# A change to a kernel

A Trainium2 kernel in raw Bass. Each change is traced through the code before it is run; then its result is given, and at the end why.

## The inputs

From the reference program:

~~~python
kernel_name = 'mk_prb_d1_jaxref_r8_52eec8'
~~~

The reference program's inputs, by name, type and shape:

~~~text
L0_attn_x: float32 [8, 1024, 128]
L0_attn_W_qkv: float32 [128, 384]
L0_attn_W_o: float32 [128, 128]
L0_ffn_centroids: float32 [8, 128]
L0_ffn_ln_g: float32 [8, 128]
L0_ffn_ln_b: float32 [8, 128]
L0_ffn_w1: float32 [8, 512, 128]
L0_ffn_b1: float32 [8, 512]
L0_ffn_w2: float32 [8, 128, 512]
L0_ffn_b2: float32 [8, 128]
~~~

## The kernel

This version passes the check below. Parts that the changes do not touch are left out, as marked.

~~~python
import concourse.bass as bass
from concourse import mybir
from contextlib import ExitStack
F32, BF16 = mybir.dt.float32, mybir.dt.bfloat16
I32, U32 = mybir.dt.int32, mybir.dt.uint32
ALU = mybir.AluOpType
ACT = mybir.ActivationFunctionType
AX = mybir.AxisListType.X
def reach(eng, sem, value):
    if value > 0:
        eng.wait_ge(sem, value)
def moe_attention_kernel(nc, x, w_qkv, w_o, centroids, ln_g, ln_b, w1, b1, w2, b2, out):
    B, L, D = x.shape
    E, F, _ = w1.shape
    P = 128
    H = 16
    DK = D // H
    NCH = L // P
    NT = B * NCH
    NTOK = B * L
    HALF = B // 2
    NQ = NT // HALF
    G = 4
    J = H // G
    FC = F // P
    NS = NT + E - 1
    ROW = D + 4
    RING = 8
    ROUNDS = (NS + RING - 1) // RING
    DEEP = 16
    EPS = 1e-5
    BATCH = G * HALF
    NB = NT // BATCH
    CH = 64
# ... lines 35 to 47 stand in the diff
    ctx = ExitStack()
    with ctx:
        def sb(name, shape, dt=F32):
            return ctx.enter_context(nc.sbuf_tensor(name, shape, dt))
        def sem(name):
            return ctx.enter_context(nc.semaphore(name))
        S = {}
        def s(name):
            if name not in S:
                S[name] = sem(name)
            return S[name]
        def bcast(v, axis, n):
            shape = list(v.shape)
            return v.unsqueeze(axis).to_broadcast(shape[:axis] + [n] + shape[axis:])
# ... lines 62 to 65 left out
        rows = sb("rows", [P, NT, ROW])
# ... lines 67 to 74 left out
        eps = sb("eps", [P, 1])
# ... lines 76 to 85 left out
        mv = sb("mv", [P, NT, 2])
        std = sb("std", [P, 2, B])
        rstd = sb("rstd", [P, NT])
# ... lines 89 to 109 left out
        w1raw = sb("w1raw", [P, RAW, FC, D])
        w2raw = sb("w2raw", [P, RAW, F])
# ... lines 112 to 120 stand in the diff
        ones_v = sb("ones_v", [P, P])
        notbefore = sb("notbefore", [P, P], BF16)
        onesb = sb("onesb", [P, P], BF16)
        desc = sb("desc", [P, E])
        iot_i = sb("iot_i", [P, NS], I32)
        iotk = sb("iotk", [P, NS])
        cnt = sb("cnt", [P, 2, E])
# ... lines 128 to 146 stand in the diff
        yb = room[:, 2 * F + DEEP * D:2 * F + DEEP * D + 2 * D].rearrange("p (a d) -> p a d", a=2)
        BANK = 512
        sc = ctx.enter_context(nc.psum_tensor("sc", [P, G * BANK], F32))
        SC = [sc[:, g * BANK:(g + 1) * BANK] for g in range(G)]
        banks = [ctx.enter_context(nc.psum_tensor(f"bank{i}", [P, BANK], F32)) for i in range(4)]
        FA, FB, Y = banks[0], banks[1], banks[2:4]
        def own_columns(up, par, c):
            v = vz[CH * up:CH * (up + 1), par, c, 0, 0, 0, 2 * DK * up:2 * DK * up + DK]
            return bass.AP(tensor=vz, offset=v.offset,
                           ap=[[2 * NC * HALF * G * PAIRS * SW, CH], [PAIRS * SW, HALF * G], [SW + DK, PAIRS], [1, DK]])
        def values_of(up, c):
# ... lines 158 to 163 stand in the diff
        def expert_registers(eng):
            return [eng.alloc_register(f"expert{j}") for j in range(RING + 4)]
        def load_experts(eng, regs, i):
            eng.load(regs, eid_i[0:1, RING * i:RING * i + RING + 4])
            return [eng.snap(r, min_val=0, max_val=E - 1) for r in regs]
        @block.sync
        def _(sp):
            def load_tokens(c):
                if c == 2:
                    sp.wait_ge(s("lnx_act"), 2)
                if c > 2:
                    sp.wait_ge(s("lnx_act"), c)
                    sp.wait_ge(s("lnx_pool"), 2 * (c - 2))
                if c >= 2:
                    sp.wait_ge(s("lnx_dve"), c)
                sp.dma_start(xin[:, c % 2, :, :], x_v[:, c, :, :]).then_inc(s(f"x_in{c + 1}"), 16)
# ... lines 180 to 184 left out
            def load_expert(e):
                reach(sp, s("w1_ps"), e - RAW + 1)
                reach(sp, s("w2_ps"), e - RAW + 1)
                reach(sp, s("b1_fold"), e - RAW + 1)
                sp.dma_start(w1raw[:, e % RAW, :, :], w1.rearrange("e (c p) d -> p e c d", p=P)[:, e, :, :])\
# ... lines 190 to 199 stand in the diff
            sp.dma_start(small[0:E * FC, :], b1.rearrange("e (c p) -> (e c) p", p=P)).then_inc(s("small_in"), 16)
            sp.dma_start(small[E * FC:E * FC + E, :], centroids).then_inc(s("small_in"), 16)
            sp.dma_start(small[E * FC + E:E * FC + 2 * E, :], ln_g).then_inc(s("small_in"), 16)
            sp.dma_start(small[E * FC + 2 * E:NSM, :], ln_b).then_inc(s("small_in"), 16)
            load_tokens(1)
            sp.dma_start(wo[:, :], w_o).then_inc(s("wo_in"), 16)
# ... lines 206 to 212 stand in the diff
                sp.dma_start(out_v[:, c, half * HALF:(half + 1) * HALF, :], res[:, half, :, :])\
                  .then_inc(s(f"attn_out{half}"), 16)
            for n in range(NQ - 1):
                if n + 3 < NCH:
                    load_tokens(n + 3)
# ... lines 218 to 225 stand in the diff
                    sp.dma_start(b2b[:, :, :], b2.partition_broadcast(P)).then_inc(s("b2_in"), 16)
                if 3 <= n < 3 + RAW:
# ... lines 228 to 245 stand in the diff
        def _(pool):
            pool.memset(ident[:, :], 0.0).then_inc(s("pool_c"), 1)
# ... lines 248 to 254 stand in the diff
            pool.affine_select(out=causal[:, :], in_=causal[:, :], compare_op=ALU.is_ge, fill=0.0, base=CH,
                               pattern=[[1, CH]], channel_multiplier=-1).then_inc(s("pool_m"), 1)
            hm = headmask[:, :].rearrange("p (h d) -> p h d", d=DK)
            pool.affine_select(out=hm, in_=hm, compare_op=ALU.is_ge, fill=0.0, base=0,
                               pattern=[[-DK, H], [0, DK]], channel_multiplier=1).then_inc(s("pool_m"), 1)
            pool.affine_select(out=ones_v[:, :], in_=ones_v[:, :], compare_op=ALU.is_ge, fill=0.0, base=-1,
                               pattern=[[1, P]], channel_multiplier=-1).then_inc(s("pool_m"), 1)
            pool.wait_ge(s("pool_m"), 2)
            pool.affine_select(out=hm, in_=hm, compare_op=ALU.is_ge, fill=0.0, base=DK - 1,
                               pattern=[[DK, H], [0, DK]], channel_multiplier=-1).then_inc(s("pool_m"), 1)
            pool.affine_select(out=causal[0:CH, :], in_=causal[0:CH, :], compare_op=ALU.is_ge, fill=0.0, base=0,
                               pattern=[[1, CH]], channel_multiplier=-1).then_inc(s("pool_m"), 1)
# ... lines 267 to 275 stand in the diff
            pool.wait_ge(s("vz_zero1"), NC)
            def ln_norm(st, tiles):
                c = STEPS[st][0]
                pool.wait_ge(s("rstd_ready"), st + 1)
                for b in tiles:
                    t = c * B + b
                    last = pool.tensor_scalar(rows[:, t, 0:D], xin[:, c % 2, b, :], mv[:, t, 0:1], rstd[:, t:t + 1],
                                              ALU.subtract, ALU.mult)
                last.then_inc(s("lnx_pool"), 1)
            def values_own(n):
                pool.wait_ge(s("v_sb"), n + 1)
                reach(pool, s("av_ps"), 2 * (n - 1))
                if n == 0:
                    pool.wait_ge(s("vz_zero0"), NC)
                reach(pool, s("pr_even"), min(2 * n, ROUTED))
                pool.tensor_copy(own_columns(0, n % 2, 0), values_of(0, 0))
                pool.tensor_copy(own_columns(1, n % 2, 1), values_of(1, 1)).then_inc(s("vz_own"), 1)
                pool.wait_ge(s("vz_own"), n + 1)
            def mask_scores(h):
                pool.wait_ge(s("se_sb"), h + 1)
# ... lines 296 to 308 stand in the diff
                pool.wait_ge(s("dsta_sb"), n + 1)
# ... lines 310 to 312 left out
                else:
                    pool.tensor_tensor(smid[:, :, :], state[:, half * HALF:(half + 1) * HALF, :], dstate[:, 0, :, :],
                                       ALU.add).then_inc(s("smid_ready"), 1)
            def state_end(n):
# ... lines 317 to 320 left out
                pool.tensor_tensor(state[:, half * HALF:(half + 1) * HALF, :], smid[:, :, :], dstate[:, 1, :, :],
                                   ALU.add).then_inc(s("state_ready"), 1)
            values_own(0)
            for h in range(ROUTED):
                n = h // 2
                mask_scores(h)
                if h % 2 == 0:
                    state_middle(n)
                    state_end(n)
                    if n + 1 < NCH:
                        ln_norm(n + 2, range(4))
# ... lines 332 to 339 stand in the diff
                a = k % DEEP
                pool.wait_ge(s("ye_ready"), k + 1)
                pool.indirect_dma_start(out_rows,
                                        bass.IndirectOffsetOnAxis(ap=xs[:, a, D + 2:D + 3].bitcast(U32), axis=0),
                                        ye[:, a, :], None, bounds_check=NTOK - 1, oob_is_err=False,
                                        compute_op=ALU.add).then_inc(s(f"out_done{a}"), 16)
# ... lines 346 to 348 left out
        def _(act):
# ... lines 350 to 368 left out
            def affT_copy(b):
                act.wait_ge(s("affT_ps"), b + 1)
                reach(act, s("aff_ps"), b)
                nc.scalar.activation(affT[:, :], Y[0][:, :], ACT.Copy).then_inc(s("affT_sb"), 1)
            def q_expand(n, j):
# ... lines 374 to 376 left out
                ins = nc.scalar.activation(qx[:, n % 2, :, j, :], FA[:, :].rearrange("p (i t) -> p i t", t=P), ACT.Copy,
                                           scale=gmask[:, j * DK:j * DK + 1])
                if j == J - 1:
                    ins.then_inc(s("qx_sb"), 1)
# ... lines 381 to 387 left out
            def k_root(n):
                act.wait_ge(s("kvar_ready"), n + 1)
# ... lines 390 to 395 stand in the diff
                nc.scalar.activation(pr[:, h % 2, 0, :], SC[0], ACT.Copy).then_inc(s("se_sb"), 1)
# ... lines 397 to 408 left out
            def small_copy():
                act.wait_ge(s("small_ps"), 1)
                nc.scalar.activation(smallT[:, 0:NSM], Y[1][:, 0:NSM], ACT.Copy).then_inc(s("small_sb"), 1)
# ... lines 412 to 419 left out
            def y_copy(n):
                act.wait_ge(s("av_ps"), 2 * n + 2)
                reach(act, s("out_ps"), n - 1)
                nc.scalar.activation(y[:, n % 2, :], Y[n % 2][:, :], ACT.Copy).then_inc(s("y_sb"), 1)
# ... lines 424 to 447 left out
            for h in range(NH):
# ... lines 449 to 453 left out
                if h % 2 == 0:
                    if more:
# ... lines 456 to 465 stand in the diff
                        kn_copy(n + 1)
# ... lines 467 to 472 stand in the diff
                        k_root(n + 1)
                        for j in range(1, J):
                            q_expand(n + 1, j)
                    if n < 8 and n % 2 == 1:
# ... lines 477 to 485 stand in the diff
                        values_own(n + 1)
# ... lines 487 to 498 left out
            def se_relu(k, e):
                act.wait_ge(s("h_ps"), k + 1)
                reach(act, s("d_ps"), k - 1)
                for c in range(FC):
# ... lines 503 to 508 stand in the diff
            y_copy(NQ - 1)
# ... lines 510 to 515 stand in the diff
                for a in range(min(RING, NS - RING * i)):
                    k = RING * i + a
# ... lines 518 to 523 stand in the diff
            def link(ins):
                chain[0] += 1
                ins.then_inc(s("dve_chain"), 1)
# ... lines 527 to 532 stand in the diff
                nc.vector.memset(desc[:, e:e + 1], float(E - e))
# ... lines 534 to 553 left out
            def ln_inverse(st):
                c, lo, hi = STEPS[st]
                dve.wait_ge(s("std_ready"), st + 1)
                nc.vector.reciprocal(rstd[:, c * B + lo:c * B + hi], std[:, c % 2, lo:hi]).then_inc(s("rstd_ready"), 1)
                dve.wait_ge(s("rstd_ready"), st + 1)
            def ln_shift(st):
                c, lo, hi = STEPS[st]
                nc.vector.scalar_tensor_tensor(out=nmr[:, c * B + lo:c * B + hi], in0=mv[:, c * B + lo:c * B + hi, 0],
                                               scalar=-1.0, in1=rstd[:, c * B + lo:c * B + hi], op0=ALU.mult,
                                               op1=ALU.mult).then_inc(s("nmr_ready"), 1)
            def ln_norm(st, tiles):
                c = STEPS[st][0]
                for b in tiles:
                    t = c * B + b
                    last = nc.vector.tensor_scalar(rows[:, t, 0:D], xin[:, c % 2, b, :], mv[:, t, 0:1], rstd[:, t:t + 1],
                                                   ALU.subtract, ALU.mult)
# ... lines 570 to 576 stand in the diff
            ln_shift(0)
# ... lines 578 to 584 left out
            nc.vector.tensor_tensor(wk, wk, bcast(tmp_nt[:, 0:H], 2, DK), ALU.subtract).then_inc(s("wqkv_ready"), 1)
# ... lines 586 to 598 left out
            def k_var(n):
                dve.wait_ge(s("sq_ready"), n + 1)
                nc.vector.tensor_reduce(out=kvar[:, :], in_=sq[:, :].rearrange("p (h d) -> p h d", d=DK), axis=AX,
                                        op=ALU.add).then_inc(s("kvar_ready"), 1)
            def k_rstd(n):
                dve.wait_ge(s("kstd_ready"), n + 1)
                nc.vector.reciprocal(krs[:, :], kstd[:, :]).then_inc(s("krs_ready"), 1)
            def v_scale(n, bank):
# ... lines 607 to 611 left out
                nc.vector.tensor_tensor(vp[:, :].rearrange("p (q d) -> p q d", d=DK),
                                        bank[:, :].rearrange("p (q d) -> p q d", d=DK), bcast(krs[:, :], 2, DK),
                                        ALU.mult).then_inc(s("v_sb"), 1)
            def score_mask(h):
                dve.wait_ge(s("sc_ps"), h + 1)
                reach(dve, s("av_ps"), h - 1)
                a = by_act(h)
                nc.vector.tensor_tensor(pr[:, h % 2, a:G, :].rearrange("p g (j t) -> p (g j) t", t=CH),
                                        sc[:, a * BANK:G * BANK].rearrange("p (j t) -> p j t", t=CH),
                                        bcast(causal[:, :], 1, (G - a) * PAIR * TW // CH), ALU.mult).then_inc(s("so_sb"), 1)
            def dstate_first(n):
                dve.wait_ge(s("ds_ps"), n + 1)
                reach(dve, s("smid_ready"), n)
                nc.vector.tensor_tensor(dstate[:, 0, :, :], Y[n % 2][:, 0:HALF * GW].rearrange("p (i k) -> p i k", k=GW),
                                        bcast(smask[:, :], 1, HALF), ALU.mult).then_inc(s("dsta_sb"), 1)
            def dstate_second(n):
                reach(dve, s("state_ready"), n)
                nc.vector.tensor_tensor(dstate[:, 1, :, :], FA[:, 0:HALF * GW].rearrange("p (i k) -> p i k", k=GW),
                                        bcast(smask[:, :], 1, HALF), ALU.mult).then_inc(s("dstb_sb"), 1)
            def state_steps(n):
# ... lines 632 to 634 left out
                nc.vector.tensor_tensor(smid[:, :, :], st, dstate[:, 0, :, :], ALU.add).then_inc(s("smid_ready"), 1)
# ... lines 636 to 638 left out
                nc.vector.tensor_tensor(st, smid[:, :, :], dstate[:, 1, :, :], ALU.add).then_inc(s("state_ready"), 1)
            def result(n):
# ... lines 641 to 643 left out
                nc.vector.tensor_tensor(res[:, half, :, :], Y[n % 2][:, :].rearrange("p (i d) -> p i d", d=D),
                                        res[:, half, :, :], ALU.add).then_inc(s("res_ready"), 1)
            def b1_fold(e):
# ... lines 647 to 653 left out
                nc.vector.tensor_tensor(b1T[:, e * FC:(e + 1) * FC], smallT[:, e * FC:(e + 1) * FC], fold[:, :],
                                        ALU.add).then_inc(s("b1_fold"), 1)
            def over_e(v):
                return bcast(v, 2, E)
            def over_t(v, n=NT):
                return bcast(v, 1, n)
            def aff_copy(b):
                dve.wait_ge(s("aff_ps"), b + 1)
                nc.vector.tensor_copy(aff[:, b * BATCH:(b + 1) * BATCH, :].rearrange("p (g i) e -> p i g e", g=G),
                                      Y[0][:, :].rearrange("p (i g r) -> p i g r", i=HALF, g=G)[:, :, :, 0:E])\
                    .then_inc(s("aff_sb"), 1)
# ... lines 665 to 674 stand in the diff
            def count(b):
                first = b * BATCH
                cur = ohb[:, first:first + BATCH, :]
                step = 1
                while step < BATCH:
                    last_step = 2 * step == BATCH
                    nxt = total[:, first:first + BATCH, :] if last_step else scan[:, 0 if step in (1, 4) else 1, :, :]
                    nc.vector.tensor_copy(nxt[:, 0:step, :], cur[:, 0:step, :])
                    ins = nc.vector.tensor_tensor(nxt[:, step:BATCH, :], cur[:, step:BATCH, :],
                                                  cur[:, 0:BATCH - step, :], ALU.add)
                    if last_step and b == 0:
                        ins.then_inc(s("counted"), 1)
                    else:
                        link(ins)
                    cur = nxt
                    step *= 2
                if b:
# ... lines 692 to 723 stand in the diff
                dve.wait_ge(s(f"se_in{a}"), 16 * (k // DEEP + 1))
                reach(dve, s("sex_ps"), k - 1)
                nc.vector.tensor_scalar(xss[:, k % 2, :], xs[:, a, 0:D], xs[:, a, D:D + 1], None, ALU.mult)\
                    .then_inc(s("xss_ready"), 1)
            def se_weights(k, e):
                reach(dve, s("d_ps"), k - 2)
                nc.vector.tensor_copy(ws[:, k % 3, :], wts[:, bass.ds(e * WE, WE)]).then_inc(s("ws_ready"), 1)
# ... lines 731 to 736 stand in the diff
                a = k % DEEP
                reach(dve, s(f"out_done{a}"), 16 * (k // DEEP))
                dve.wait_ge(s("yb_ready"), k + 1)
                dve.wait_ge(s("d_ps"), k + 1)
                nc.vector.scalar_tensor_tensor(out=ye[:, a, :], in0=banks[k % 2][:, 0:D],
                                               scalar=xs[:, a, D + 1:D + 2], in1=yb[:, k % 2, :], op0=ALU.mult,
                                               op1=ALU.add).then_inc(s("ye_ready"), 1)
# ... lines 744 to 752 left out
            nc.vector.tensor_copy(iotk[:, :], iot_i[:, :])
            nc.vector.tensor_copy(rows[:, :, D + 2].bitcast(I32), id_i[:, :])
            for h in range(NH):
                n = h // 2
                more = n + 1 < NQ
# ... lines 758 to 765 stand in the diff
                    if n >= LATE:
                        state_steps(n)
                    if norm:
                        ln_inverse(n + 2)
                        ln_shift(n + 2)
# ... lines 771 to 782 stand in the diff
                    if n >= 8:
                        b1_fold(n - 8)
                    if n == NQ - 1:
                        regs = expert_registers(dve)
                        dve.wait_ge(s("eid_ready"), 1)
# ... lines 788 to 792 left out
                else:
# ... lines 794 to 816 stand in the diff
            dve.wait_ge(s("sc_ps"), NH)
            dve.wait_ge(s("b2_in"), 16)
            se_scale(2)
            for i in range(ROUNDS):
# ... lines 821 to 833 left out
        def _(pe):
            mm = nc.tensor.matmul
# ... lines 836 to 840 left out
            def small_transpose():
                pe.wait_ge(s("small_in"), 64)
                nc.tensor.transpose(Y[1][:, 0:NSM], small[:, :], ident[0:NSM, 0:NSM]).then_inc(s("small_ps"), 1)
# ... lines 844 to 852 left out
            def affinities(b):
                n = 2 * b + 1
                pe.wait_ge(s("res_ready"), n)
# ... lines 856 to 922 left out
            def scores(h):
# ... lines 924 to 929 left out
                for b in range(PAIR):
                    i = h % 2 * PAIR + b
                    for c in range(NC):
                        tok = slice(i * P + CH * c, i * P + CH * (c + 1))
                        at = b * TW + c * PAIRS * CH
                        for up in range(2):
                            for g in range(G):
                                r = slice(SW * g, SW * (g + 1))
                                last = mm(SC[g][CH * up:CH * (up + 1), at:at + PAIRS * CH],
                                          kT[r, n % 2, tok], qx[r, n % 2, i, 2 * up:2 * up + 2, CH * c:CH * (c + 1)],
                                          start=True, stop=True)
                last.then_inc(s("sc_ps"), 1)
            def bank_y_free(n):
# ... lines 943 to 950 stand in the diff
                    pe.wait_ge(s("dsta_sb"), n + 1)
# ... lines 952 to 969 left out
            def products(h):
# ... lines 971 to 976 left out
                pe.wait_ge(s("pr_even"), min(h + 1, ROUTED))
# ... lines 978 to 989 left out
            def output(n):
                pe.wait_ge(s("y_sb"), n + 1)
# ... lines 992 to 997 stand in the diff
            pe.wait_ge(s("xT_sb"), 1)
# ... lines 999 to 1005 left out
            for h in range(NH):
# ... lines 1007 to 1010 left out
                if h % 2 == 0:
# ... lines 1012 to 1021 left out
                    if more:
# ... lines 1023 to 1039 stand in the diff
                        pe.wait_ge(s("qT_sb"), n + 2)
                    if norm:
# ... lines 1042 to 1049 left out
                        w2_transpose(n - 7)
                    if n < 8 and n % 2 == 1:
# ... lines 1052 to 1063 stand in the diff
                nc.tensor.transpose(SC[k % 2][:, 0:P], xss[:, k % 2, :], ident[:, :]).then_inc(s("sex_ps"), 1)
            def se_up(k):
# ... lines 1066 to 1079 left out
            pe.wait_ge(s("se_sb"), ROUTED)
            pe.wait_ge(s("so_sb"), NH)
# ... lines 1082 to 1098 left out
def kernel(**inputs):
# ... lines 1100 to 1109 left out
    args.append(nc.dram_tensor("out_dram", inputs["L0_attn_x"].shape, _mybir.dt.from_np(_np.dtype("float32")),
                               kind="ExternalOutput").ap())
# ... lines 1112 to 1114 left out
~~~

## The check

Each version is built for the chip and then run in the instruction-level simulator with its race detector on. The run must end, and the outputs must be finite and agree with the reference within bounds. A version can fail by a data race, a semaphore race, a deadlock, NaN or inf, wrong values, a read of memory that it has not written, or a refusal by the build. The simulator fills memory that was never written with NaN and refuses most reads of bytes that still belong to an earlier tile.

## Change 1, to the kernel above

~~~diff
--- before.py
+++ after.py
@@ -35,13 +35,15 @@
     NC = P // CH
     PAIRS = J // 2
     LATE = 9
+    RT = 72
+    assert RT >= NTOK // P + 1
     PAIR = 2
     NH = NT // PAIR
     ROUTED = LATE * HALF // PAIR
     STEPS = [(0, 0, B // 2), (0, B // 2, B)] + [(c, 0, B) for c in range(1, NCH)]
     RAW = 3
     x_v = x.rearrange("b (c p) d -> p c b d", p=P)
-    slots_d = nc.dram_tensor("slots_d", (NS * P, ROW), F32, kind="Internal").ap()
+    slots_d = nc.dram_tensor("slots_d", ((E * RT + 1) * P, ROW), F32, kind="Internal").ap()
     out_v = out.rearrange("b (c p) d -> p c b d", p=P)
     slots_v = slots_d.rearrange("(k p) r -> p k r", p=P)
     out_rows = out.rearrange("b l d -> (b l) d")
@@ -112,9 +114,9 @@
         affT = sb("affT", [P, HALF * P])
         aff = sb("aff", [P, NT, E])
         rt1 = sb("rt1", [P, BATCH, E])
+        rank = sb("rank", [P, BATCH, E])
         scan = sb("scan", [P, 2, BATCH, E], BF16)
         total = sb("total", [P, NT, E], BF16)
-        rank = sb("rank", [P, NT, E])
         wide = sb("wide", [P, NS * E])
         eidf = wide[:, :].rearrange("p (k e) -> p k e", e=E)
         ohb = sb("ohb", [P, NT, E], BF16)
@@ -128,19 +130,23 @@
         cnt_i = sb("cnt_i", [P, E], I32)
         before = sb("before", [P, E, E])
         ahead = sb("ahead", [P, E, E])
-        first = sb("first", [P, E], BF16)
+        base = sb("base", [P, E], BF16)
+        tail0_i = sb("tail0_i", [P, E], I32)
+        tail_i = sb("tail_i", [P, E], I32)
         fold = sb("fold", [P, FC])
         id_i = sb("id_i", [P, NT], I32)
-        mx = sb("mx", [P, NT])
         tmp_nt = sb("tmp_nt", [P, NT])
         tmp_nt2 = sb("tmp_nt2", [P, NT])
         top = sb("top", [P, NT])
         pos_i = sb("pos_i", [P, NT], I32)
         eid_i = sb("eid_i", [P, NS + RING], I32)
+        place = sb("place", [P, NS + 1])
+        place_i = sb("place_i", [P, NS + 1], I32)
         xs = rows[:, 0:DEEP, :]
-        empty = sb("empty", [P, RING, ROW])
+        empty = sb("empty", [P, ROW])
         xss = wide[:, 0:2 * D].rearrange("p (a d) -> p a d", a=2)
         xsT = wide[:, 2 * D:4 * D].rearrange("p (a d) -> p a d", a=2)
+        assert NS * E >= 4 * D
         room = qx[:, :, :, :, :].rearrange("p a i j t -> p (a i j t)")
         ht = room[:, 0:2 * F].rearrange("p (a f) -> p a f", a=2)
         ye = room[:, 2 * F:2 * F + DEEP * D].rearrange("p (k d) -> p k d", d=D)
@@ -158,6 +164,8 @@
             return vp[CH * c:CH * (c + 1), :].rearrange("p (q j d) -> p q j d", j=J, d=DK)[:, :, 2 * up:2 * up + 2, :]
         def by_act(h):
             return 1 if h < ROUTED else 0
+        def sent(h):
+            return min(NT, max(0, h - 6) + 2 * max(0, h - 14) + max(0, h - ROUTED))
         def out_early(n):
             return n % 2 == 1 and n < 9
         block = ctx.enter_context(nc.Block())
@@ -190,10 +198,15 @@
                   .then_inc(s(f"w_in{e % RAW}"), 16)
                 sp.dma_start(w2raw[:, e % RAW, :], w2.rearrange("e d f -> d e f")[:, e, :])\
                   .then_inc(s(f"w_in{e % RAW}"), 16)
-            def zero_slots(i):
-                rows_of = slots_d.rearrange("(p k) r -> p k r", p=P)
-                last = min(RING * (i + 1), NS)
-                sp.dma_start(rows_of[:, RING * i:last, :], empty[:, 0:last - RING * i, :]).then_inc(s("slots_zero"), 16)
+            def fill_tails():
+                sp.wait_ge(s("zero_ready"), 2)
+                sp.dma_start(slots_d[E * RT * P:(E * RT + 1) * P, :], empty[:, :]).then_inc(s("tails"), 16)
+                sp.wait_ge(s("tail_ready"), 1)
+                regs = [sp.alloc_register(f"tail{e}") for e in range(E)]
+                sp.load(regs, tail_i[0:1, 0:E])
+                for e in range(E):
+                    row = sp.snap(regs[e], min_val=0, max_val=((E - 1) * RT + RT - 1) * P)
+                    sp.dma_start(slots_d[bass.ds(row, P), :], empty[:, :]).then_inc(s("tails"), 16)
             for st, (c, lo, hi) in enumerate(STEPS[:2]):
                 sp.dma_start(xin[:, c, lo:hi, :], x_v[:, c, lo:hi, :]).then_inc(s(f"x_in{st}"), 16)
             sp.dma_start(wqkv[:, :], w_qkv).then_inc(s("wqkv_in"), 16)
@@ -206,7 +219,6 @@
             load_resid(0)
             load_resid(1)
             load_tokens(2)
-            sp.wait_ge(s("zero_ready"), 2)
             def store_quad(n):
                 c, half = n // 2, n % 2
                 sp.wait_ge(s("res_ready"), n + 1)
@@ -218,8 +230,6 @@
                 if n:
                     store_quad(n - 1)
                     load_resid(n + 1)
-                if RING * n < NS:
-                    zero_slots(n)
                 if n == 2:
                     sp.dma_start(lbb[:, :, :], ln_b.partition_broadcast(P)).then_inc(s("lb_in"), 16)
                 if n == 4:
@@ -228,18 +238,27 @@
                     load_expert(n - 3)
                 if n >= 9 and n - 9 + RAW < E:
                     load_expert(n - 9 + RAW)
+                if n == LATE + 1:
+                    fill_tails()
             store_quad(NQ - 2)
-            def load_slots(k):
-                a = k % DEEP
-                reach(sp, s(f"out_done{a}"), 16 * (k // DEEP))
-                sp.dma_start(xs[:, a, :], slots_v[:, k, :]).then_inc(s(f"se_in{a}"), 16)
+            tiles = [sp.alloc_register(f"tile{j}") for j in range(RING)]
+            def load_slots(i):
+                last = min(RING, NS - RING * i)
+                sp.load(tiles[0:last], place_i[0:1, RING * i:RING * i + last])
+                for j in range(last):
+                    k = RING * i + j
+                    a = k % DEEP
+                    tile = sp.snap(tiles[j], min_val=0, max_val=E * RT)
+                    reach(sp, s(f"out_done{a}"), 16 * (k // DEEP))
+                    sp.dma_start(xs[:, a, :], slots_v[:, bass.ds(tile, 1), :]).then_inc(s(f"se_in{a}"), 16)
+            sp.wait_ge(s("eid_ready"), 1)
+            sp.wait_ge(s("tails"), 16 * (E + 1))
             for a in range(2):
                 sp.wait_ge(s(f"scattered{a}"), 16 * NT // 2)
-            for k in range(RING):
-                load_slots(k)
+            load_slots(0)
             store_quad(NQ - 1)
-            for k in range(RING, NS):
-                load_slots(k)
+            for i in range(1, ROUNDS):
+                load_slots(i)
             for a in range(DEEP):
                 sp.wait_ge(s(f"out_done{a}"), 16 * ((NS - a + DEEP - 1) // DEEP))
         @block.gpsimd
@@ -248,7 +267,7 @@
             pool.memset(causal[:, :], 1.0).then_inc(s("pool_c"), 1)
             pool.memset(headmask[:, :], 1.0).then_inc(s("pool_c"), 1)
             pool.memset(ones_v[:, :], 1.0).then_inc(s("pool_c"), 1)
-            pool.memset(empty[:, :, :], 0.0).then_inc(s("zero_ready"), 1)
+            pool.memset(empty[:, :], 0.0).then_inc(s("zero_ready"), 1)
             pool.wait_ge(s("pool_c"), 4)
             pool.affine_select(out=ident[:, :], in_=ident[:, :], compare_op=ALU.not_equal, fill=1.0, base=0,
                                pattern=[[-1, P]], channel_multiplier=1).then_inc(s("ident_ready"), 1)
@@ -267,9 +286,10 @@
             pool.iota(iot_i[:, :], [[1, NS]], base=0, channel_multiplier=0).then_inc(s("pool_m"), 1)
             pool.iota(id_i[:, :].rearrange("p (c b) -> p c b", b=B), [[P, NCH], [L, B]], base=0,
                       channel_multiplier=1).then_inc(s("pool_m"), 1)
+            pool.iota(tail0_i[:, :], [[RT * P, E]], base=0, channel_multiplier=0).then_inc(s("pool_m"), 1)
             pool.wait_ge(s("zero_ready"), 1)
-            pool.memset(empty[:, :, D + 2].bitcast(I32), NTOK).then_inc(s("zero_ready"), 1)
-            pool.wait_ge(s("pool_m"), 7)
+            pool.memset(empty[:, D + 2:D + 3].bitcast(I32), NTOK).then_inc(s("zero_ready"), 1)
+            pool.wait_ge(s("pool_m"), 8)
             pool.wait_ge(s("lnx_dve"), 2)
             for c in range(NC):
                 pool.memset(vz[:, 1, c, :, :, :, :], 0.0).then_inc(s("vz_zero1"), 1)
@@ -296,13 +316,11 @@
                 pv = pr[:, h % 2, 0, :].rearrange("p (j t) -> p j t", t=CH)
                 pool.tensor_tensor(pv, pv, bcast(causal[:, :], 1, PAIR * TW // CH), ALU.mult).then_inc(s("pr_even"), 1)
             def scatter_rows(t):
-                if t == 0:
-                    pool.wait_ge(s("slots_zero"), 16 * ((NS + RING - 1) // RING))
-                    pool.wait_ge(s("route_done"), 1)
-                    pool.wait_ge(s("rows_done"), 1)
-                    pool.wait_ge(s("gate_ready"), 1)
+                if t % BATCH == 0:
+                    pool.wait_ge(s("route_done"), t // BATCH + 1)
+                    pool.wait_ge(s("rows_done"), t // BATCH + 1)
                 pool.indirect_dma_start(slots_d, bass.IndirectOffsetOnAxis(ap=pos_i[:, t:t + 1], axis=0),
-                                        rows[:, t, :], None, bounds_check=NS * P - 1, oob_is_err=False)\
+                                        rows[:, t, :], None, bounds_check=E * RT * P - 1, oob_is_err=False)\
                     .then_inc(s(f"scattered{t % 2}"), 16)
             def state_middle(n):
                 half = n % 2
@@ -332,8 +350,12 @@
                         ln_norm(n + 2, (4,))
                 elif n + 1 < LATE:
                     values_own(n + 1)
-            for t in range(NT):
-                scatter_rows(t)
+                for t in range(sent(h), sent(h + 1)):
+                    scatter_rows(t)
+            for h in range(ROUTED, NH):
+                pool.wait_ge(s("sc_ps"), h + 1)
+                for t in range(sent(h), sent(h + 1)):
+                    scatter_rows(t)
             for half in range(2):
                 pool.wait_ge(s(f"attn_out{half}"), 16 * NCH)
             def scatter_out(k):
@@ -390,6 +412,11 @@
                 reach(act, s("krs_ready"), n)
                 nc.scalar.activation(kstd[:, :], kvar[:, :], ACT.Sqrt, scale=1.0 / DK, bias=eps[:, 0:1])\
                     .then_inc(s("kstd_ready"), 1)
+            def second_root(b):
+                act.wait_ge(s("var2_ready"), b + 1)
+                tiles = slice(b * BATCH, (b + 1) * BATCH)
+                nc.scalar.activation(tmp_nt2[:, tiles], tmp_nt[:, tiles], ACT.Sqrt, bias=eps[:, 0:1])\
+                    .then_inc(s("std2_ready"), 1)
             def score_copy(h):
                 act.wait_ge(s("sc_ps"), h + 1)
                 reach(act, s("av_ps"), h - 1)
@@ -456,10 +483,6 @@
                         kT_copy(n + 1)
                     if norm:
                         ln_root(n + 2)
-                    if n == 8:
-                        act.wait_ge(s("var2_ready"), 1)
-                        nc.scalar.activation(tmp_nt2[:, :], tmp_nt[:, :], ACT.Sqrt, bias=eps[:, 0:1])\
-                            .then_inc(s("std2_ready"), 1)
                     if n:
                         y_copy(n - 1)
                     if more:
@@ -467,6 +490,8 @@
                         k_square(n + 1)
                     if norm:
                         ln_norm(n + 2, (5, 6))
+                    if n in (2, 4, 6, 8):
+                        second_root(n // 2 - 1)
                 else:
                     if more:
                         q_expand(n + 1, 0)
@@ -477,9 +502,6 @@
                         affT_copy(n // 2)
                     if more:
                         q_copy(n + 1)
-                    if n == 8:
-                        act.wait_ge(s("mx_part"), NB)
-                        nc.scalar.activation(rows[:, :, D + 1], mx[:, :], ACT.Sigmoid).then_inc(s("gate_ready"), 1)
                     if more:
                         values_across(n + 1)
                     if more and n + 1 >= LATE:
@@ -503,6 +525,14 @@
                     last = nc.scalar.activation(ht[:, k % 2, c * P:(c + 1) * P], SC[2 + k % 2][:, c * P:(c + 1) * P],
                                                 ACT.Relu, bias=b1T[:, bass.ds(e * FC + c, 1)])
                 last.then_inc(s("ht_sb"), 1)
+            def se_gates(i):
+                last = min(RING, NS - RING * i)
+                for j in range(last):
+                    k = RING * i + j
+                    act.wait_ge(s(f"se_in{k % DEEP}"), 16 * (k // DEEP + 1))
+                a = RING * i % DEEP
+                nc.scalar.activation(xs[:, a:a + last, D + 1], xs[:, a:a + last, D + 1], ACT.Sigmoid)\
+                    .then_inc(s("gates"), 1)
             act.wait_ge(s("eid_ready"), 1)
             regs = expert_registers(act)
             e = load_experts(act, regs, 0)
@@ -510,6 +540,7 @@
             se_xT(0)
             se_xT(1)
             act.wait_ge(s("b1_fold"), E)
+            se_gates(0)
             for i in range(ROUNDS):
                 if i:
                     e = load_experts(act, regs, i)
@@ -518,6 +549,8 @@
                     se_relu(k, e[a + 2])
                     if k + 2 < NS:
                         se_xT(k + 2)
+                    if a == RING // 2 and i + 1 < ROUNDS:
+                        se_gates(i + 1)
         @block.vector
         def _(dve):
             chain = [0]
@@ -527,6 +560,8 @@
                 dve.wait_ge(s("dve_chain"), chain[0])
             nc.vector.memset(eps[:, :], EPS).then_inc(s("eps_ready"), 1)
             nc.vector.memset(onesb[:, :], 1.0)
+            for e in range(E):
+                nc.vector.memset(base[:, e:e + 1], float(e * RT))
             nc.vector.memset(eid_i[:, 0:2], 0)
             nc.vector.memset(eid_i[:, NS + 2:NS + RING], 0)
             for e in range(E):
@@ -570,7 +605,7 @@
                 last.then_inc(s("lnx_dve"), 1)
             ln_stats(0, range(*STEPS[0][1:]))
             ln_moments(0)
-            dve.wait_ge(s("pool_m"), 7)
+            dve.wait_ge(s("pool_m"), 8)
             nc.vector.tensor_reduce(out=gmask[:, :], in_=headmask[:, :].rearrange("p (g k) -> p k g", g=G), axis=AX,
                                     op=ALU.add).then_inc(s("masks_ready"), 1)
             ln_inverse(0)
@@ -665,10 +700,8 @@
             def choose(b):
                 tiles = slice(b * BATCH, (b + 1) * BATCH)
                 dve.wait_ge(s("aff_sb"), b + 1)
-                ins = nc.vector.tensor_reduce(out=mx[:, tiles], in_=aff[:, tiles, :], axis=AX, op=ALU.max)
-                ins.then_inc(s("mx_part"), 1)
-                dve.wait_ge(s("mx_part"), b + 1)
-                link(nc.vector.tensor_tensor(rt1[:, :, :], aff[:, tiles, :], over_e(mx[:, tiles]), ALU.is_ge))
+                link(nc.vector.tensor_reduce(out=rows[:, tiles, D + 1], in_=aff[:, tiles, :], axis=AX, op=ALU.max))
+                link(nc.vector.tensor_tensor(rt1[:, :, :], aff[:, tiles, :], over_e(rows[:, tiles, D + 1]), ALU.is_ge))
                 link(nc.vector.tensor_tensor(rt1[:, :, :], rt1[:, :, :], over_t(desc[:, :], BATCH), ALU.mult))
                 link(nc.vector.tensor_reduce(out=top[:, tiles], in_=rt1[:, :, :], axis=AX, op=ALU.max))
                 link(nc.vector.tensor_tensor(ohb[:, tiles, :], rt1[:, :, :], over_e(top[:, tiles]), ALU.is_equal))
@@ -692,32 +725,44 @@
                     dve.wait_ge(s("counted"), b)
                     nc.vector.tensor_tensor(cur, cur, over_t(total[:, first - 1, :], BATCH), ALU.add)\
                         .then_inc(s("counted"), 1)
-            def second_norm():
-                link(nc.vector.tensor_tensor(tmp_nt[:, :], rstd[:, :], rstd[:, :], ALU.mult))
-                nc.vector.tensor_tensor(tmp_nt[:, :], tmp_nt[:, :], mv[:, :, 1], ALU.mult).then_inc(s("var2_ready"), 1)
-            def second_rstd():
-                dve.wait_ge(s("std2_ready"), 1)
-                nc.vector.reciprocal(rows[:, :, D], tmp_nt2[:, :]).then_inc(s("rows_done"), 1)
+            def second_norm(b):
+                tiles = slice(b * BATCH, (b + 1) * BATCH)
+                link(nc.vector.tensor_tensor(tmp_nt[:, tiles], rstd[:, tiles], rstd[:, tiles], ALU.mult))
+                nc.vector.tensor_tensor(tmp_nt[:, tiles], tmp_nt[:, tiles], mv[:, tiles, 1], ALU.mult)\
+                    .then_inc(s("var2_ready"), 1)
+            def second_rstd(b):
+                tiles = slice(b * BATCH, (b + 1) * BATCH)
+                dve.wait_ge(s("std2_ready"), b + 1)
+                nc.vector.reciprocal(rows[:, tiles, D], tmp_nt2[:, tiles]).then_inc(s("rows_done"), 1)
+            def ranks(b):
+                dve.wait_ge(s("rank_ps"), b + 1)
+                if b == NB - 1:
+                    link(nc.vector.tensor_scalar(cnt_i[:, :], Y[1][:, BATCH * E:BATCH * E + E], float(P - 1), None, ALU.add))
+                nc.vector.tensor_tensor(rank[:, :, :], Y[1][:, 0:BATCH * E].rearrange("p (t e) -> p t e", e=E),
+                                        ohb[:, b * BATCH:(b + 1) * BATCH, :], ALU.mult).then_inc(s("rank_sb"), 1)
+            def places(b):
+                tiles = slice(b * BATCH, (b + 1) * BATCH)
+                dve.wait_ge(s("rank_sb"), b + 1)
+                link(nc.vector.tensor_reduce(out=top[:, tiles], in_=rank[:, :, :], axis=AX, op=ALU.add))
+                nc.vector.tensor_copy(pos_i[:, tiles], top[:, tiles]).then_inc(s("route_done"), 1)
             def tiles_of_experts():
-                dve.wait_ge(s("cnt_ps"), 1)
-                link(nc.vector.tensor_scalar(cnt_i[:, :], Y[1][:, 0:E], float(P - 1), None, ALU.add))
+                nc.vector.scalar_tensor_tensor(out=tail_i[:, :], in0=cnt_i[:, :], scalar=float(1 - P), in1=tail0_i[:, :],
+                                               op0=ALU.add, op1=ALU.add).then_inc(s("tail_ready"), 1)
+                dve.wait_ge(s("tail_ready"), 1)
                 link(nc.vector.tensor_scalar(cnt_i[:, :], cnt_i[:, :], 7, None, ALU.arith_shift_right))
                 link(nc.vector.tensor_copy(cnt[:, 0, :], cnt_i[:, :]))
                 link(nc.vector.tensor_tensor(ahead[:, :, :], over_t(cnt[:, 0, :], E), before[:, :, :], ALU.mult))
                 link(nc.vector.tensor_reduce(out=cnt[:, 1, :], in_=ahead[:, :, :], axis=AX, op=ALU.add))
-                nc.vector.tensor_copy(first[:, :], cnt[:, 1, :]).then_inc(s("first_ready"), 1)
-            def places():
-                dve.wait_ge(s("rank_ps"), 1)
-                nc.vector.tensor_tensor(rank[:, :, :], Y[1][:, :].rearrange("p (t e) -> p t e", e=E), ohb[:, :, :],
-                                        ALU.mult).then_inc(s("rank_sb"), 1)
-                dve.wait_ge(s("rank_sb"), 1)
-                link(nc.vector.tensor_reduce(out=top[:, :], in_=rank[:, :, :], axis=AX, op=ALU.add))
-                nc.vector.tensor_copy(pos_i[:, :], top[:, :]).then_inc(s("route_done"), 1)
+                link(nc.vector.tensor_tensor(cnt[:, 1, :], cnt[:, 0, :], cnt[:, 1, :], ALU.add))
             def experts_of_slots():
-                link(nc.vector.tensor_tensor(cnt[:, 0, :], cnt[:, 0, :], cnt[:, 1, :], ALU.add))
-                link(nc.vector.tensor_tensor(eidf, over_t(cnt[:, 0, :], NS), bcast(iotk[:, :], 2, E), ALU.is_le))
-                link(nc.vector.tensor_reduce(out=iotk[:, :], in_=eidf, axis=AX, op=ALU.add))
-                nc.vector.tensor_scalar(eid_i[:, 2:NS + 2], iotk[:, :], float(E - 1), None, ALU.min)\
+                link(nc.vector.tensor_scalar(cnt[:, 0, :], cnt[:, 0, :], -1.0, float(RT), ALU.mult, ALU.add))
+                link(nc.vector.tensor_tensor(eidf, over_t(cnt[:, 1, :], NS), bcast(iotk[:, :], 2, E), ALU.is_le))
+                link(nc.vector.tensor_reduce(out=place[:, 0:NS], in_=eidf, axis=AX, op=ALU.add))
+                link(nc.vector.tensor_scalar(eid_i[:, 2:NS + 2], place[:, 0:NS], float(E - 1), None, ALU.min))
+                link(nc.vector.tensor_tensor(eidf, eidf, over_t(cnt[:, 0, :], NS), ALU.mult))
+                link(nc.vector.tensor_reduce(out=place[:, 0:NS], in_=eidf, axis=AX, op=ALU.add))
+                link(nc.vector.tensor_tensor(place[:, 0:NS], place[:, 0:NS], iotk[:, :], ALU.add))
+                nc.vector.tensor_scalar(place_i[:, 0:NS], place[:, 0:NS], float(E * RT), None, ALU.min)\
                     .then_inc(s("eid_ready"), 1)
             def se_scale(k):
                 a = k % DEEP
@@ -731,6 +776,7 @@
             def se_shift(k, e):
                 a = k % DEEP
                 reach(dve, s("ye_ready"), k - 1)
+                dve.wait_ge(s("gates"), k // RING + 1)
                 nc.vector.scalar_tensor_tensor(out=yb[:, k % 2, :], in0=b2b[:, e, :], scalar=xs[:, a, D + 1:D + 2],
                                                in1=xs[:, a, 0:D], op0=ALU.mult, op1=ALU.add).then_inc(s("yb_ready"), 1)
             def se_result(k):
@@ -758,8 +804,8 @@
                 norm = n + 1 < NCH
                 stat = n + 2 < NCH
                 if h % 2 == 0:
-                    if n == 9:
-                        places()
+                    if n in (3, 5, 7, 9):
+                        ranks(n // 2 - 1)
                     score_mask(h)
                     dstate_first(n)
                     dstate_second(n)
@@ -771,12 +817,14 @@
                         ln_norm(n + 2, (7,))
                     if stat:
                         ln_stats(n + 3, range(4))
-                    if n in (2, 4, 6):
+                    if n in (2, 4, 6, 8):
+                        second_norm(n // 2 - 1)
                         choose(n // 2 - 1)
-                    if n == 8:
-                        count(3)
-                        second_rstd()
-                    if n == 9:
+                    if n in (3, 5, 7, 9):
+                        places(n // 2 - 1)
+                    if n == LATE:
+                        tiles_of_experts()
+                    if n == LATE + 1:
                         experts_of_slots()
                     if n and out_early(n):
                         result(n - 1)
@@ -794,23 +842,19 @@
                     if more:
                         k_var(n + 1)
                     score_mask(h)
-                    if n == 8:
-                        tiles_of_experts()
                     if more:
                         k_rstd(n + 1)
                         v_scale(n + 1, FB)
                     if n and not out_early(n):
                         result(n - 1)
+                    if n in (2, 4, 6, 8):
+                        count(n // 2 - 1)
+                        second_rstd(n // 2 - 1)
                     if stat:
                         ln_stats(n + 3, range(4, B))
                         ln_moments(n + 3)
-                    if n in (2, 4, 6):
-                        count(n // 2 - 1)
                     if n < 8 and n % 2 == 1:
                         aff_copy(n // 2)
-                    if n == 7:
-                        choose(3)
-                        second_norm()
             se_scale(0)
             se_scale(1)
             result(NQ - 1)
@@ -943,8 +987,8 @@
                 reach(pe, s("res_ready"), n - 1)
                 if n % 2 == 0 and 2 <= n <= 8:
                     pe.wait_ge(s("aff_sb"), n // 2)
-                if n == 9:
-                    pe.wait_ge(s("rank_sb"), 1)
+                if n in (3, 5, 7, 9):
+                    pe.wait_ge(s("rank_sb"), n // 2)
             def inter_first(n):
                 half = n % 2
                 if n >= 2:
@@ -992,6 +1036,19 @@
                 for i in range(HALF):
                     last = mm(Y[n % 2][:, i * D:(i + 1) * D], y[:, n % 2, i * P:(i + 1) * P], wo[:, :], start=True, stop=True)
                 last.then_inc(s("out_ps"), 1)
+            def rank_tokens(b):
+                n = 2 * b + 2
+                tiles = slice(b * BATCH, (b + 1) * BATCH)
+                pe.wait_ge(s("res_ready"), n)
+                pe.wait_ge(s("counted"), b + 1)
+                to = Y[1][:, 0:BATCH * E]
+                mm(to, notbefore[:, :], ohb[:, tiles, :].rearrange("p t e -> p (t e)"), start=True, stop=False)
+                mm(to, onesb[:, :], total[:, tiles, :].rearrange("p t e -> p (t e)"), start=False, stop=False)
+                last = mm(to.rearrange("p (t e) -> p t e", e=E), onesb[:, :], bcast(base[:, :], 1, BATCH), start=False,
+                          stop=True)
+                if b == NB - 1:
+                    last = mm(Y[1][:, BATCH * E:BATCH * E + E], onesb[:, :], total[:, NT - 1, :], start=True, stop=True)
+                last.then_inc(s("rank_ps"), 1)
             x_transpose(0, SC[0])
             keep_busy(9)
             pe.wait_ge(s("wqkv_in"), 16)
@@ -1023,17 +1080,11 @@
                         q_project(n + 1)
                 else:
                     products(h - 1)
-                    if n == 8:
-                        pe.wait_ge(s("y_sb"), 8)
-                        pe.wait_ge(s("counted"), NB)
-                        mm(Y[1][:, 0:E], onesb[:, :], total[:, NT - 1, :], start=True, stop=True).then_inc(s("cnt_ps"), 1)
                     if n < 8 and n % 2 == 1:
                         affinities(n // 2)
                     if more:
                         v_project(n + 1, FB)
                     inter_second(n)
-                    if n == 8:
-                        pe.wait_ge(s("first_ready"), 1)
                     if n and not out_early(n):
                         output(n - 1)
                     if more:
@@ -1052,12 +1103,8 @@
                         affinities_back(n // 2)
                     if n == 0:
                         small_transpose()
-                    if n == 8:
-                        pe.wait_ge(s("res_ready"), 8)
-                        mm(Y[1][:, :], notbefore[:, :], ohb[:, :, :].rearrange("p t e -> p (t e)"), start=True, stop=False)
-                        mm(Y[1][:, :], onesb[:, :], total[:, :, :].rearrange("p t e -> p (t e)"), start=False, stop=False)
-                        mm(Y[1][:, :].rearrange("p (t e) -> p t e", e=E), onesb[:, :], bcast(first[:, :], 1, NT),
-                           start=False, stop=True).then_inc(s("rank_ps"), 1)
+                    if n in (2, 4, 6, 8):
+                        rank_tokens(n // 2 - 1)
             def se_trans(k):
                 pe.wait_ge(s("xss_ready"), k + 1)
                 reach(pe, s("sex_sb"), k - 1)
~~~

### Trace

1. Hunks in diff order.
- Constants: `RT = 72`; `slots_d` grows to `(E*RT+1)*P` rows.
- Buffers: `rank` shrinks to one batch, `first` becomes `base`, `mx` goes, `tail0_i`, `tail_i`, `place`, `place_i` come, `empty` loses its ring.
- `sent(h)` added.
- SP: `zero_slots` becomes `fill_tails` (`tails`, `tail_ready`); `load_slots` takes dynamic tiles.
- Pool: one more iota (`pool_m` 8); scatters spread over `h`.
- ACT: `second_root(b)`, `se_gates(i)`; gate and root at n == 8 removed.
- DVE: `base` memsets, `choose`, `second_norm(b)`, `second_rstd(b)`, `ranks`, `places`, `tiles_of_experts`, `experts_of_slots`, a `gates` wait.
- PE: `rank_tokens(b)` in `Y[1]`, `bank_y_free` waits, removed `cnt_ps` and `first_ready` blocks.

2. Sizes. The old full-bank view `Y[1]` as `(t e)` gives NT*E = 512; `Y` viewed as `(i d)` gives HALF*D = 512. These fit B = 8, HALF = 4, D = 128, NT = 64, E = 8, BATCH = 16, NB = 4, NQ = 16, NH = 32, ROUTED = 18, NS = 71, ROUNDS = 9. `wide` has 568 columns against 4*D = 512. SBUF shrinks through `empty` and `rank`.

3. Are the rank numbers exact? `base` holds e*72, at most 504 = 63*8, exact in BF16. Multiplying by `onesb` sums 128 partitions, giving e*72*128, the first row of the expert's region. `total` is at most 64. Sums stay below 73,856, exact in fp32. `base` is memset by DVE without an increment, but PE first reads it after `counted`, which DVE raises much later. Closed.

4. `count(0)` raises `counted` to 1; `count(b)` waits for b and raises b+1. `rank_tokens(b)` waits for b+1, so `ohb` and the cumulative `total` are there. The extra product at b = 3 goes to columns 128:136 with `start=True`. As the Trainium skill's PSUM page states, that clears bits of the bank, not data, and the rank group has already ended. Nothing is lost.

5. Who else holds `Y[1]`? At n = 2, `pe.wait_ge(s("res_ready"), n)` needs result(1), the last reader of output(1). The next user is n = 3, where `bank_y_free` waits for `rank_sb` 1. At n = 9 it waits for 4, while `ranks(3)` reads both column ranges before raising 4. The last trip has the same shape. The full `inter_first` body is left out, but the same bank at n = 8/9 was guarded at the same places before. No collision is printed.

6. Can PE, DVE and ACT stop each other at n = 2? PE at h = 5 waits for `counted` 1. DVE's h = 5 list includes `score_mask`, `v_scale`, `result(1)`, `count(0)`; the PE work that these wait for is issued before `rank_tokens`. `second_rstd(0)` waits for ACT's `second_root(0)` at h = 4, which waits for DVE `second_norm(0)` at h = 4. DVE before that needs `ln_root` from ACT, which is placed ahead of `second_root`. At n = 8 `choose(3)` needs `aff_sb` 4 from n = 7. No cycle.

7. Pool scatters. sent(6) = 0, sent(7) = 1, so t = 0 goes at h = 6, waiting for `route_done` 1 and `rows_done` 1. `places(0)` is at DVE h = 6, after `ranks(0)`; DVE needs nothing that Pool does later than its h = 6 norms. sent(16) = 14, sent(17) = 17: t = 16 goes at h = 16, routed at h = 10. sent(21) = 32: t = 32 goes at h = 21, routed at h = 14. sent(25) = 48: t = 48 goes at h = 25, routed at h = 18. sent(29) = 64, so all are sent, 32 per semaphore, matching `16 * NT // 2`.

8. Are whole rows ready at a scatter? Column D is covered by `rows_done`. Column D+1 is written by the first linked op of `choose`, before `route_done`. Batch b covers chunks 2b and 2b+1, normalized before n = 2b+2; ACT's part precedes its `second_root`, and the ranks themselves descend from attention on those rows. Ids in D+2 come from an early DVE copy. The removed `gate_ready` wait has no remaining duty, since the sigmoid moved.

9. Every row read must be written. `tail_i` = count + 127 - 127 + e*RT*P; 128 rows follow the last token, covering the ragged tile. A count of 8192 reaches 8320 rows against 9216, so no neighbour is touched. The last tile, E*RT, is filled separately. That is E + 1 DMAs, and `16 * (E + 1)` is the full count. Scatters and tails run unordered but name disjoint rows: ranks below count, tails from count on.

10. Tile choice. For slot k the flags `cnt1 <= k` mark finished experts; the sum of RT - cnt over them plus k gives e*RT + (k - start). For k past the total it is at least E*RT and is clamped to 576, the filled tile. `cnt[:, 1]` is made inclusive before `cnt[:, 0]` is overwritten. `place_i` is written in 0:71; round 8 reads 64:71. `eid_i` is written before the `eid_ready` increment, through a link.

11. `tail_ready`: `cnt_i` is shifted only after `dve.wait_ge(s("tail_ready"), 1)`. SP reaches `fill_tails` at n = 10, DVE made it at n = 9. `tail0_i` is covered by DVE's wait for `pool_m` 8, and the increments on Pool number eight.

12. `se_gates`. For round i+1 ACT waits for loads up to tile 8i+15, which need `out_done` of tile 8i-1. ACT is at tile 8i+4 by then, so that tile's ACT work is past. DVE's own loop is left out; printed se calls look ahead only a few tiles, and tile 8i-1 needs gates of round i-1, already raised. The sigmoid rewrites only D+1, while `se_scale` reads D and the out scatter D+2. A reload of the slot waits for `out_done`, hence for `ye_ready` and `gates`. Padding rows have D+1 = 0, giving a finite 0.5, and id NTOK, dropped by the bounds check.

13. Operands of the build. `slots_v[:, bass.ds(tile, 1), :]` is [P, 1, ROW] against `xs[:, a, :]` of [P, ROW]: equal elements and partitions, differing by a dim of one. Whether the builder accepts it is not shown. Bounds hold: tile max 576 of 577, row max 575*128 plus 128. Int32 add through fp32 stays under 2^24.

14. Weighing. No certain fault appears. The riskiest accesses are the tail fills beside unordered scatters, closed by disjoint rows (`tail_i` starts at the count) and by the waits on `tails` and `scattered` before `load_slots(0)`. The leftover doubt is the size-one dim and how dynamic DRAM writes are judged. The forecast is that the version passes.

Verdict before the run: it passes the check (chance of passing: 80 in 100).

### Result

The version failed with a data race.

~~~text
RaceCondition: Serialization hazard (Pool instruction with Q7 core 4 reading SBUF partitions 64-79 then Pool instruction with Q7 core 0 reading SBUF partitions 64-79): the earlier instruction completes at semaphore $132 >= 16 and engine Pool has only waited for $132 >= 0 when the current instruction issues; two Q7 cores both reading, or both writing, the same 16 SBUF partitions at the same time can corrupt data and hang the Pool engine (seen on trn2 hardware). Make the Pool engine wait for the earlier instruction's completion before it issues the current one.
Earlier instruction:
I-940 :  PL DMACopy out=[dt.float32@slots_d_set:[[132, 73856], [1, 132]]] in=[dt.float32@rows_set:[[8448, 128], [1, 132]], dt.int32@pos_i_set:[[64, 128], [1, 1]], R[Pool_val_73727_938]] queue=qPoolDynamic mode=Copy oob_is_err=False cce_op=AluOpType.bypass single_packet=False ant_dge_precooked=False  update:S[scattered0]+=16
Current instruction:
I-947 :  PL TensorCopy out=[dt.float32@vz_set+263184:[[4096, 64], [64, 16], [40, 2], [1, 8]]] in=[dt.float32@vp_set+32784:[[512, 64], [32, 16], [1, 16]]]  update:S[vz_own]++1
~~~

## Trying a fix

The earlier instruction is a `scatter_rows` DMA; the message has its Q7 core 4 reading partitions 64-79. The current one is the second copy of `values_own`: `values_of(1, 1)` starts at partition 64, so core 0 reads 64-79. As `sent(6)` = 0 and `sent(7)` = 1, row t = 0 is scattered at h = 6. At h = 7 Pool calls `values_own(4)`, whose `pr_even` wait covers `mask_scores`, not the DMA; hence `scattered0` needed 16 and Pool had waited for 0. The added `for t in range(sent(h), sent(h + 1))` inside the routed loop sets this off. `values_own(5)` to `values_own(8)` have the same gap. The repair tried here supplies a wait for every scatter already issued, on both parities. Inside `values_own`, one place serves all calls, and only there do printed Pool operands start at 64.

~~~diff
--- before.py
+++ after.py
@@ -309,4 +309,6 @@
                     pool.wait_ge(s("vz_zero0"), NC)
                 reach(pool, s("pr_even"), min(2 * n, ROUTED))
+                for a in range(2):
+                    reach(pool, s(f"scattered{a}"), 16 * ((sent(2 * n - 1) + 1 - a) // 2))
                 pool.tensor_copy(own_columns(0, n % 2, 0), values_of(0, 0))
                 pool.tensor_copy(own_columns(1, n % 2, 1), values_of(1, 1)).then_inc(s("vz_own"), 1)
~~~

`values_own(n)` runs at h = 2n - 1, before that trip's scatters, so exactly `sent(2 * n - 1)` rows are issued. For n = 4 the waits are 16 and 0; for n = 8, with 11 rows, 96 and 80. Each equals the full count issued, so no deadlock or partial count arises, and later scatters are ordered after the wait. For n = 0 both are zero. The remaining risk is a hidden fault, chiefly tail fills judged against unordered scatters on `slots_d`. Chance of passing: 77 in 100.

The patched version passed the check.

The run confirms that the added waits remove the reported hazard and that no second fault stood behind it in this check; the patched version was not run on a chip. The patch cures the fault and keeps the early scatters. It gives up the overlap of `values_own` with scatters still in flight, even for the copy that starts at partition 0. The waits could also stand between the two copies, since only the second copy starts at partition 64.

## Why change 1 failed

The deciding rule is in the message: two Q7 cores may not both read, or both write, one group of 16 partitions unless Pool has waited for the earlier completion. The Trainium skill's GPSIMD Engine Reference adds that consecutive Pool instructions are no barrier between cores.

Before change 1, `for t in range(NT):` stood after the loop, so the last `values_own(8)`, at h = 15, came earlier and ended on its `vz_own` wait. A trn2 chip would be exposed to the same hazard.

The trace in hindsight. Step 7 went wrong. "Pool scatters. sent(6) = 0, sent(7) = 1, so t = 0 goes at h = 6" placed the scatter correctly, but tested only whether its inputs and upstream waits were ready. It did not look at the Pool compute instructions that follow the DMA, nor at which Q7 cores they use.

Step 14 therefore ranked the wrong access as riskiest; disjoint DRAM rows do not bear on this rule. Step 13's doubt about the size-one dim is answered: the program reached the simulator, and the patched version passed. Step 14's doubt about dynamic DRAM writes is answered by the same pass.

The trace named no second fault, and the runs showed none. Step 8's clause that "the ranks themselves descend from attention on those rows" is also false, though the verdict does not turn on it: batch 0 holds tiles 0 to 15, which are quads 0 to 3, and `aff_copy(0)` runs at n = 1, when of those quads only `result(0)` has been issued.

To carry over. When a change adds or reorders Pool instructions, Pool-issued indirect DMAs among them, compare the start partitions of the operands of all those that no wait separates; where two different Q7 cores would both read, or both write, the same 16 partitions, look for a Pool wait on the earlier instruction's completion before the later one issues.
